# A change to a kernel

A Trainium2 kernel in raw Bass. Each change is traced through the code before it is run; then its result is given, and at the end why.

## The inputs

From the reference program:

~~~python
kernel_name = 'mk_flamingo_gated_d2_seqx_r4_202a75'
~~~

The reference program's inputs, by name, type and shape:

~~~text
x: float32 [4, 512, 256]
ctx_1024: float32 [4, 512, 256]
g_xattn: float32 [2]
g_ffn: float32 [2]
L0_xattn_Wq: float32 [256, 256]
L0_xattn_Wk: float32 [256, 256]
L0_xattn_Wv: float32 [256, 256]
L0_xattn_Wo: float32 [256, 256]
L0_ffn_w1s: float32 [256, 1024]
L0_ffn_w2s: float32 [256, 1024]
L0_ffn_w3s: float32 [1024, 256]
L0_ffn_W1: float32 [8, 256, 1024]
L0_ffn_W2: float32 [8, 256, 1024]
L0_ffn_W3: float32 [8, 1024, 256]
L0_ffn_Wg: float32 [256, 8]
L1_xattn_Wk: float32 [256, 256]
L1_xattn_Wv: float32 [256, 256]
L1_xattn_bv: float32 [256]
L1_xattn_Wq: float32 [256, 256]
L1_xattn_bq: float32 [256]
L1_xattn_Wo: float32 [256, 256]
L1_xattn_bo: float32 [256]
L1_ffn_W_exp: float32 [256, 1024]
L1_ffn_b_exp: float32 [1024]
L1_ffn_up_weights: float32 [10, 512, 2, 2]
L1_ffn_up_bias: float32 [1024]
L1_ffn_down_weights: float32 [10, 512, 2, 2]
L1_ffn_W_con: float32 [1024, 256]
L1_ffn_b_con: float32 [256]
L1_ffn_down_bias: float32 [256]
~~~

## The kernel

This version passes the check below. Parts that the changes do not touch are left out, as marked.

~~~python
from contextlib import ExitStack
import numpy as np
import concourse.bass as bass
from concourse import mybir
F32 = mybir.dt.float32
F32R = mybir.dt.float32r
I32 = mybir.dt.int32
U32 = mybir.dt.uint32
ALU = mybir.AluOpType
ACT = mybir.ActivationFunctionType
AX = mybir.AxisListType
P = 128
B, L, D = 4, 512, 256
T = B * L // P
TB = L // P
KD = D // P
# ... lines 17 to 19 left out
KF = F // P
NE = 8
NT = T + NE - 1
# ... lines 23 to 25 left out
U = 2 * P
# ... lines 27 to 34 left out
def build(nc, x, xT, ctxT, gates, wq0, wkv0, wo0, wg, wexp, wk1, wv1, wq1, wo1, bo1,
          weT, uplow, dnlow, high, cols, wc, bc, db, out):
    with ExitStack() as ctx:
# ... lines 38 to 69 left out
        BK = sb("BK", [P, KD])
        IDENT = sb("IDENT", [P, P])
# ... lines 72 to 92 left out
        ROWS = sb("ROWS", [P, 9 * D])
# ... lines 94 to 98 left out
        X2T = ROWS[:, 7 * D:9 * D].rearrange("p (r k t) -> p r k t", r=2, k=KD)
# ... lines 100 to 106 left out
        HA = sb("HA", [P, KF, P])
# ... lines 108 to 129 left out
        HBT = HA
# ... lines 131 to 142 left out
        PLACE = flatA[:, 2048:2048 + T * 2 * NT].rearrange("p (t n) -> p t n", t=T)
        after_place = 2048 + T * 2 * NT
        TOPS = flatA[:, after_place:after_place + T * (NT + 1)].rearrange("p (t n) -> p t n", t=T)
        HERE = flatV[:, KF * D:KF * D + T * P].rearrange("p (t m) -> p t m", t=T)
# ... lines 147 to 191 left out
        BVB = HA[:, 0:KD, :]
        BVO = BIAS[:, 0, :]
        WEFFL = [G[:, :], HA[:, :, :].rearrange("p k t -> p (k t)")]
# ... lines 195 to 206 left out
        PB = [ctx.enter_context(nc.psum_tensor(f"bank{i}", [P, 512], F32)) for i in range(8)]
# ... lines 208 to 226 left out
        oh_ok h1_done h2_done gelu_done mult_done y_done y_added av_prod av_half recip""".split()
# ... lines 228 to 309 left out
        def tile(n):
            return n // 2, n % 2
        def first(jp, n):
            return isinstance(jp[0], int) and num(jp) < n
# ... lines 314 to 343 left out
        FOLD = [PB[n] for n in (1, 2, 3, 4)]
# ... lines 345 to 349 left out
        def _(sp):
# ... lines 351 to 401 left out
            sp.wait_ge(s["y_done"], T)
# ... lines 403 to 429 left out
        def _(gp):
# ... lines 431 to 456 left out
            done = [0]
            def run(ins):
                done[0] += 1
                ins.then_inc(pool, 1)
            def settle():
                gp.wait_ge(pool, done[0])
# ... lines 463 to 538 left out
            fetch(0)
            fetch(1)
            def high(n, m, width, stage, at):
                for q in range(4):
                    c0, c1, cf = high_pair(n, stage, q)
                    settle()
                    for i, (src, k) in enumerate(((c0, 0), (c1, 1), (c0, 2), (c1, 3))):
                        run(gp.tensor_scalar(TMPH[:, i, 0:width], m[:, src, :], cf[k], 1.0, ALU.mult, ALU.mult))
                    settle()
                    run(gp.tensor_tensor(m[:, c0, :], TMPH[:, 0, 0:width], TMPH[:, 1, 0:width], ALU.add))
                    run(gp.tensor_tensor(m[:, c1, :], TMPH[:, 2, 0:width], TMPH[:, 3, 0:width], ALU.add))
                    if at + q < NT:
                        fetch(at + q)
            fetch(2)
            fetch(3)
            fetch(4)
            fetch(5)
            gp.wait_ge(c_in, 16 * 5)
            gp.wait_ge(late_in, 16 * 4)
            gp.wait_ge(z_first, 6 * 4)
            for i, st in enumerate(reversed(range(HIGH - 1))):
                high(1, Z, D, st, 6 + 4 * i)
            settle()
            gp.nop().then_inc(z_high, 1)
            gp.wait_ge(rt_sb, KF)
            for st in range(HIGH):
                high(0, RT, W1P, st, 14 + 4 * st)
            settle()
            run(gp.tensor_tensor(BH[:, :], RT[:, :, D], UPB, ALU.add))
            settle()
            gp.nop().then_inc(rt_high, 1)
            for r in range(2):
                gp.wait_ge(ys_out[r], 16 * ((NT + 1 - r) // 2))
            def gather(u):
                if u >= 2:
                    gp.wait_ge(x2_added, u - 1)
                for q in range(2):
                    t = 2 * u + q
                    gp.indirect_dma_start(out=YG[:, t % TB, :], out_offset=None, in_=ys,
                                          in_offset=bass.IndirectOffsetOnAxis(ap=POS[:, t:t + 1], axis=0))\
                        .then_inc(gathered[u % 2], 16)
            def roots(u, at, eps, rstd):
                gp.wait_ge(c[eps], u + 1)
                gp.tensor_tensor(RS[:, at:at + 2], VE[:, at:at + 2], spread(MHALF[:, :], 1, 2), ALU.pow)\
                    .then_inc(c[rstd], 1)
            gp.wait_ge(pos_ready, 1)
            gather(0)
            gather(1)
            roots(0, 0, "c_eps", "c_rstd")
            roots(1, 0, "c_eps", "c_rstd")
            gather(2)
            roots(0, 2, "d_eps", "d_rstd")
            roots(2, 0, "c_eps", "c_rstd")
            for u in range(1, UNITS):
                if u + 2 < UNITS:
                    gather(u + 2)
                if u + 2 < UNITS:
                    roots(u + 2, 0, "c_eps", "c_rstd")
                roots(u, 2, "d_eps", "d_rstd")
        @block.tensor
        def _(pe):
            def product(dst, lhs, rhs, chunks, signal=None):
                for k in range(chunks):
                    last = pe.matmul(dst, lhs(k), rhs(k), start=(k == 0), stop=(k == chunks - 1))
                if signal is not None:
                    last.then_inc(signal, 1)
            def parts(dst, lhs, rhs, chunks, signal=None):
                for k in range(chunks):
                    (lh, ll), (rh, rl) = lhs(k), rhs(k)
                    for n, (a, b) in enumerate(((lh, rh), (lh, rl), (ll, rh))):
                        last = pe.matmul(dst, f32r(a), f32r(b), start=(k == 0 and n == 0),
                                         stop=(k == chunks - 1 and n == 2))
                if signal is not None:
                    last.then_inc(signal, 1)
            def flip(bank, src, signal, n=KD):
                for k in range(n):
                    last = pe.transpose(bank[:, k * P:(k + 1) * P], src[:, k * P:(k + 1) * P], IDENT[:, :])
                last.then_inc(signal, 1)
            pe.nop().then_inc(slot_uses, 1)
            pe.wait_ge(consts, 6)
# ... lines 619 to 634 stand in the diff
                if first(t3, 1):
                    pe.wait_ge(wg_in, 48)
                    pe.wait_ge(slot_in[2], 16)
                else:
                    pe.wait_ge(s["x2T_sb"], n3)
                flip(PB[3], AO[:, :], s["aT_done"])
            def out_rows(t3):
                n3 = num(t3)
                pe.wait_ge(s["aT_sb"], n3 + 1)
# ... lines 644 to 655 stand in the diff
            def gate(t3):
                pe.wait_ge(s["x2T_sb"], num(t3) + 1)
                product(PB[5][:, 0:NE], lambda k: X2T[:, t3[1], k, :], lambda k: WG[:, k, :], KD, s["gate_done"])
            def step(of):
                t0, t3, t4 = of(0), of(3), of(4)
                if t3 is not None:
                    attended(t3)
                if t4 is not None:
                    up_half(t4, 1)
                if t3 is not None:
                    out_rows(t3)
                if t0 is not None and first(t0, 1):
                    warm(PB[0], 8)
                    pe.wait_ge(exact, 6)
                    pe.wait_ge(wq_in, 16)
                    product(PB[5][:, 0:D], lambda k: rounded(ONES[:, :]), lambda k: WQ0[:, k, :], KD,
                            s["early_ps"])
                    pe.wait_ge(w_in, 32)
                    product(PB[6][:, 0:D], lambda k: CTX[:, 0, k, :], lambda k: WKV0[:, k, 0:D], KD, s["early_ps"])
                    pe.wait_ge(s["wq_ready"], 1)
                    queries(t0)
                    product(PB[4][:, D:2 * D], lambda k: CTX[:, 0, k, :], lambda k: WKV0[:, k, D:2 * D], KD,
                            s["kv_done"])
                elif t0 is not None:
                    n = num(t0)
                    pe.wait_ge(tile_in[t0[1]], 48 * t0[0] + 48)
                    pe.wait_ge(s["kv_sb"], n)
                    product(PB[4][:, :], lambda k: CTX[:, t0[1], k, :], lambda k: WKV0[:, k, :], KD,
                            s["kv_done"])
                    if t4 is None:
# ... lines 686 to 695 stand in the diff
                    gate(t3)
                    up_half(t3, 0)
                if t0 is not None and first(t0, 2) and not first(t0, 1):
                    fold_up()
            def warm(bank, n):
                for _ in range(n):
                    pe.matmul(bank[:, 0:P], IDENT[:, :], IDENT[:, :], start=True, stop=True)
            def queries(t0):
                pe.wait_ge(tile_in[t0[1]], 48 * t0[0] + 48)
                if not first(t0, 1):
                    pe.wait_ge(s["qk_prod"], num(t0))
                product(PB[1][:, 0:D], lambda k: XT[t0[1]][:, k, :], lambda k: WQ0[:, k, :], KD, s["q_done"])
            def pair_products():
                pe.wait_ge(c_in, 16 * 5)
                for bank, a, b in ((PB[6], WQ1, WK1), (PB[7], WV1, WO1)):
                    for m in range(KD):
                        product(bank[:, m * D:(m + 1) * D], lambda k: a[:, k, m * P:(m + 1) * P], lambda k: b[:, k, :],
                                KD, pair_ps if m == KD - 1 else None)
                for m in range(KD):
                    product(PB[2][:, m:m + 1], lambda k: WK1[:, k, m * P:(m + 1) * P], lambda k: BQ[:, k:k + 1], KD,
                            pair_ps if m == KD - 1 else None)
            def fold_up():
                pe.wait_ge(pair_sb, 3)
                pe.wait_ge(bvb_ready, KD)
                product(PB[2][:, 0:D], lambda k: BVB[:, k, :], lambda k: WO1[:, k, :], KD, pair_ps)
                pe.wait_ge(e_up, 1)
                pe.wait_ge(we_in, 16)
                for m in range(KF):
                    if m >= 2:
                        pe.wait_ge(rt_sb, m - 1)
                    product(PB[6 + m % 2][:, 0:W1P], lambda k: GROW[:, 1, m * P:(m + 1) * P],
                            lambda k: WET[:, m, :], 1, rt_ps)
                pe.wait_ge(rt_sb, KF)
                pe.wait_ge(pair_sb, 4)
            def ranks():
                pe.wait_ge(exact, 6)
                pe.wait_ge(s["oh_ok"], 1)
                pe.matmul(PB[1][:, 0:T * NE], f32r(ABOVE[:, :]), f32r(OH[:, :, :].rearrange("p t e -> p (t e)")),
                          start=True, stop=False)
                for t in range(T - 1):
                    last = pe.matmul(PB[1][:, (t + 1) * NE:T * NE].rearrange("p (t e) -> p t e", e=NE),
                                     f32r(ONES[:, :]), f32r(spread(OH[:, t:t + 1, :], 1, T - 1 - t)),
                                     start=False, stop=(t == T - 2))
                last.then_inc(rank_ps, 1)
                pe.matmul(PB[4][:, 0:T * NE], f32r(ONES[:, :]), f32r(OH[:, :, :].rearrange("p t e -> p (t e)")),
                          start=True, stop=True).then_inc(rank_ps, 1)
            def inverse():
                for t in range(T):
                    if t % 8 == 0:
                        pe.wait_ge(here_ok, 3 + t // 8)
                    last = pe.matmul(PB[4][:, 0:2 * NT], f32r(HERE[:, t, :]), f32r(PLACE[:, t, :]),
                                     start=(t == 0), stop=(t == T - 1))
                last.then_inc(rank_ps, 1)
# ... lines 749 to 771 stand in the diff
                return [pe.value_load(TAB[0:1, r, n:n + 1], min_val=lo, max_val=hi)
                        for r, (lo, hi) in enumerate([(0, SLOTS - 1)] + SLOTS * [(16, 64)])]
            held_for = {}
            def expert_flip(t0):
# ... lines 776 to 782 stand in the diff
                    pe.wait_ge(e["sT_lo"], n)
                pe.wait_ge(xs_in[t0[1]], 16 * t0[0] + 16)
# ... lines 785 to 793 stand in the diff
                        pe.wait_ge(e["sT_lo"], n + 1)
                        pe.wait_ge(e["w1_lo"], n - SPLIT1 + 1)
                        parts(PB[2][:, :], lambda k: (XSTH[t1[1]][:, k, :], XSTL[t1[1]][:, k, :]),
                              lambda k: (W1H[:, k, :], W1L[:, k, :]), KD, e["b_h1"])
                        continue
                    product(PB[1 + hf][:, :], lambda k: XST[:, t1[1], k, :],
                            lambda k: slot_part(slot, k * F + hf * 512, 512), KD, e["b_h1"])
                if t0 is not None:
                    if n == 0:
                        pe.wait_ge(tables, 1)
                    held_for[n + 1] = placed(n + 1)
                    expert_flip(t0)
                pe.wait_ge(e["sT_lo"], n + 1)
                for hf in range(2):
                    at = slice(hf * 512, (hf + 1) * 512)
                    pe.wait_ge(e["w2_lo"], 2 * n + hf + 1)
                    if not first(t1, 1):
                        pe.wait_ge(e["b_mult"], 2 * n + hf - 1)
                    parts(PB[3 + hf][:, :], lambda k: (XSTH[t1[1]][:, k, :], XSTL[t1[1]][:, k, :]),
                          lambda k: (W2H[:, k, at], up_low(n)[:, k, at]), KD, e["b_h2"])
            def expert_down(t2):
                n2 = num(t2)
                if not first(t2, 1):
                    pe.wait_ge(e["by_sb"], n2)
                w3h, w3l = down_parts(n2)
                for r in range(2):
                    pe.wait_ge(e["hT_lo"], 2 * n2 + r + 1)
                    pe.wait_ge(e["w3_lo"], 2 * n2 + r + 1)
                    for k in range(4 * r, 4 * r + 4):
                        for i, (a, b) in enumerate(((HBT, w3h), (HBT, w3l), (HBTL, w3h))):
                            last = pe.matmul(PB[7][:, 0:D], f32r(a[:, k, :]), f32r(b[:, k, :]),
                                             start=(k == 0 and i == 0), stop=(k == KF - 1 and i == 2))
                last.then_inc(slot_uses, 1)
            def fold_turn(n):
                k, m0 = n // 4, 2 * (n % 4)
                if n == 0:
                    pe.wait_ge(rt_high, 1)
                if n >= 4:
                    pe.wait_ge(wm_sb, n - 3)
                for h in range(2):
                    last = pe.transpose(FOLD[n % 4][:, h * P:(h + 1) * P],
                                        RT[:, m0 + h, k * P:(k + 1) * P], IDENT[:, :])
                last.then_inc(wm_ps, 1)
            def step_b(of):
                t0, t1, t2 = of(0), of(1), of(2)
                if t2 is not None:
                    n2 = num(t2)
                    for r in range(2):
                        pe.wait_ge(e["b_mult"], 2 * n2 + 1 + r)
                        if not first(t2, 1):
                            pe.wait_ge(e["hT_lo"], 2 * n2 + r - 1)
                        flip(PB[5 + r], HB[:, r * 512:(r + 1) * 512], e["hT_done"], 4)
                if t1 is not None:
                    expert_up(t1, t0)
                elif t0 is not None:
                    expert_flip(t0)
                if t2 is not None:
                    if n2 == NT - 1:
                        for n in range(4):
                            fold_turn(n)
                    expert_down(t2)
            sweep_b(step_b)
            def fill(use, make):
                bank, k, before = ring(*use)
                if before:
                    pe.wait_ge(ring_free[k], before)
                make(bank, ring_full[k])
            def flips(bank, at, u, ready, signal):
                for q in range(2):
                    pe.wait_ge(c[ready], 2 * u + q + 1)
                    for k in range(KD):
                        last = pe.transpose(bank[:, (KD * q + k) * P:(KD * q + k + 1) * P],
                                            XNC[:, at + q, k * P:(k + 1) * P], IDENT[:, :])
                last.then_inc(c[signal], 1)
            def queries(u):
                pe.wait_ge(c["c_xT_sb"], u + 1)
                def make(bank, full):
                    for m in range(KD):
                        at = slice(m * P, (m + 1) * P)
                        parts(bank[:, m * U:(m + 1) * U], lambda k: (WQK[k][:, at], WQKL[k][:, at]),
# ... lines 874 to 958 left out
            def last_rows():
                d = UNITS - 1
                banks = (PB[1], PB[3])
                def down_part(i):
                    pe.wait_ge(c["h_split"], 4 * d + i + 1)
                    for q in range(2):
                        at = slice(q * P, (q + 1) * P)
                        for k in (2 * i, 2 * i + 1):
                            for n, (a, b) in enumerate(((H4, MDN), (H4, MDNL), (H4L, MDN))):
                                last = pe.matmul(banks[q][:, 0:D], f32r(a[:, k, at]), f32r(b[:, k, :]),
                                                 start=(k == 0 and n == 0), stop=(k == KF - 1 and n == 2))
                        if i == 3:
                            last.then_inc(c["last_down"], 1)
                def down_around_flips(bank, full):
                    at = slice(P, 2 * P)
                    for k in range(KF):
                        if k == 2:
                            flips(PB[5], 2, d, "d_xn", "d_xT")
                        for n, (a, b) in enumerate(((H4, MDN), (H4, MDNL), (H4L, MDN))):
                            last = pe.matmul(bank[:, 0:D], f32r(a[:, k, at]), f32r(b[:, k, :]),
                                             start=(k == 0 and n == 0), stop=(k == KF - 1 and n == 2))
                    last.then_inc(full, 1)
# ... lines 981 to 988 left out
            def fold(i):
                def make(bank, full):
                    for h in range(2):
                        m = 2 * i + h
                        product(bank[:, h * D:(h + 1) * D], lambda k: EC[:, m * P:(m + 1) * P],
# ... lines 994 to 1014 left out
        def _(act):
            def gelu(t4, hf):
                n = 2 * num(t4) + hf
                act.wait_ge(s["h1_done"], n + 1)
                if not first(t4, 1):
                    act.wait_ge(s["mult_done"], n - 1)
                act.activation(G[:, hf * 512:(hf + 1) * 512], PB[6][:, :], ACT.Gelu).then_inc(s["gelu_done"], 1)
# ... lines 1022 to 1045 left out
            def normal_rows(t3):
                act.wait_ge(s["x2T_done"], num(t3) + 1)
                act.activation(X2T[:, t3[1], :, :].rearrange("p k t -> p (k t)"), PB[3][:, 0:D], ACT.Copy)\
# ... lines 1049 to 1068 left out
            def step(of):
                t0, t1, t3, t4 = of(0), of(1), of(3), of(4)
                if t4 is not None:
                    gelu(t4, 0)
# ... lines 1073 to 1076 left out
                if t4 is not None:
                    gelu(t4, 1)
# ... lines 1079 to 1324 left out
        def _(dve):
# ... lines 1326 to 1407 left out
            def add_shared(t4):
                n4 = num(t4)
                dve.wait_ge(s["y_done"], n4 + 1)
                dve.scalar_tensor_tensor(X[:, n4, :], PB[2][:, 0:D], TG[:, 2:3], X[:, n4, :],
                                         ALU.mult, ALU.add).then_inc(s["y_added"], 1)
            def step(of):
                t0, t1, t2, t3, t4 = of(0), of(1), of(2), of(3), of(4)
# ... lines 1415 to 1418 left out
                if t4 is not None:
                    mult(t4, 0)
# ... lines 1421 to 1424 left out
                if t4 is not None:
                    mult(t4, 1)
# ... lines 1427 to 1446 left out
                if t4 is not None:
                    add_shared(t4)
# ... lines 1449 to 1492 left out
            def mult(t, hf):
                n = 2 * num(t) + hf
                dve.wait_ge(s["gelu_done"], n + 1)
                dve.wait_ge(s["h2_done"], n + 1)
                dve.tensor_tensor(HA[:, 4 * hf:4 * hf + 4, :].rearrange("p k t -> p (k t)"),
                                  PB[7][:, :], G[:, hf * 512:(hf + 1) * 512], ALU.mult)\
                    .then_inc(s["mult_done"], 1)
# ... lines 1500 to 1648 left out
            def lower(lo, value, high, done):
                dve.tensor_tensor(f32r(lo), value, rounded(high), ALU.subtract).then_inc(done, 1)
# ... lines 1651 to 1698 left out
            def lower_queries(u):
                bank, k, _ = ring("queries", u)
                dve.wait_ge(c["q_high"], KD * u + KD)
                for m in range(KD):
                    last = dve.scalar_tensor_tensor(f32r(QTL[:, m, :]), bank[:, m * U:(m + 1) * U], BK[:, m:m + 1],
                                                    rounded(QT[:, m, :]), ALU.add, ALU.subtract)
                last.then_inc(ring_free[k], 1)
# ... lines 1706 to 1901 left out
~~~

## The check

Each version is built for the chip and then run in the instruction-level simulator with its race detector on. The run must end, and the outputs must be finite and agree with the reference within bounds. A version can fail by a data race, a semaphore race, a deadlock, NaN or inf, wrong values, a read of memory that it has not written, or a refusal by the build. The simulator fills memory that was never written with NaN and refuses most reads of bytes that still belong to an earlier tile. The race detector takes semaphore waits and drains, with what follows from them, as order. Queue order serves between TensorE's matmuls and transposes, except in the row-tile case below; on another engine it does not order a compute instruction's write after an earlier compute instruction's read, whatever the distance. It also counts as data races, when nothing orders them, two engines on one PSUM bank and 32-partition quadrant, reads included; two matmuls from different row tiles of one tiling mode into one bank and quadrant; and two Pool instructions in which different Q7 cores both read or both write the same 16 partitions, the cores being counted from each operand's start partition. A wait on an engine's compute instruction covers its earlier compute instructions. Most reads of SBUF or PSUM bytes last written under another tensor's name are refused, padding included.

## Change 1, to the kernel above

~~~diff
--- before.py
+++ after.py
@@ -619,16 +619,17 @@
             W1 = SLOT[:, 2, 0:KD * F].rearrange("p (k f) -> p k f", k=KD)
             W2 = SLOT[:, 2, KD * F:2 * KD * F].rearrange("p (k f) -> p k f", k=KD)
             W3 = SLOT[:, 2, 2 * KD * F:WS].rearrange("p (c d) -> p c d", c=KF)
-            def up_half(t3, hf):
+            def up_half(t3, hf, start=0, stop=8):
                 n = 2 * num(t3) + hf
-                for bank, w, done, free in ((PB[6], W1, "h1_done", "gelu_done"),
-                                            (PB[7], W2, "h2_done", "mult_done")):
-                    if not (first(t3, 1) and hf == 0):
+                for i in range(start, stop):
+                    bank, w, done, free = ((PB[6], W1, "h1_done", "gelu_done"),
+                                           (PB[7], W2, "h2_done", "mult_done"))[i // 4]
+                    q = i % 4
+                    m = 4 * hf + q
+                    if q == 0 and not (first(t3, 1) and hf == 0):
                         pe.wait_ge(s[free], n)
-                    for q in range(4):
-                        m = 4 * hf + q
-                        product(bank[:, q * P:(q + 1) * P], lambda k: w[:, k, m * P:(m + 1) * P],
-                                lambda k: X2T[:, t3[1], k, :], KD, s[done] if q == 3 else None)
+                    product(bank[:, q * P:(q + 1) * P], lambda k: w[:, k, m * P:(m + 1) * P],
+                            lambda k: X2T[:, t3[1], k, :], KD, s[done] if q == 3 else None)
             def attended(t3):
                 n3 = num(t3)
                 pe.wait_ge(s["a_ready"], n3 + 1)
@@ -644,12 +645,18 @@
                 if not first(t3, 1):
                     pe.wait_ge(s["lg_sb"], n3)
                 product(PB[5][:, 0:D], lambda k: AT[:, k, :], lambda k: WO0[:, k, :], KD, s["o_done"])
-            def down_rows(t4):
+            def down_rows(t4, start=0, stop=KF):
                 n4 = num(t4)
-                pe.wait_ge(s["mult_done"], 2 * n4 + 2)
-                if not first(t4, 1):
-                    pe.wait_ge(s["y_added"], n4)
-                product(PB[2][:, 0:D], lambda k: HA[:, k, :], lambda k: W3[:, k, :], KF, s["y_done"])
+                for k in range(start, stop):
+                    if k == 0:
+                        pe.wait_ge(s["mult_done"], 2 * n4 + 1)
+                        if not first(t4, 1):
+                            pe.wait_ge(s["y_added"], n4)
+                    if k == 4:
+                        pe.wait_ge(s["mult_done"], 2 * n4 + 2)
+                    last = pe.matmul(PB[2][:, 0:D], HA[:, k, :], W3[:, k, :], start=(k == 0), stop=(k == KF - 1))
+                if stop == KF:
+                    last.then_inc(s["y_done"], 1)
             def normal_rows(t3):
                 pe.wait_ge(s["xn2_ready"], 3 * num(t3) + 3)
                 flip(PB[3], XH[:, t3[1], :], s["x2T_done"])
@@ -686,10 +693,13 @@
                         queries(t0)
                     if first(t0, 2):
                         pair_products()
+                last_step = t4 is not None and t0 is None
                 if t4 is not None:
-                    down_rows(t4)
+                    down_rows(t4, 0, 6 if last_step else KF)
                 if t3 is not None:
                     normal_rows(t3)
+                if last_step:
+                    down_rows(t4, 6)
                 if t0 is not None and t4 is not None:
                     queries(t0)
                 if t3 is not None:
@@ -749,23 +759,27 @@
             def drain():
                 a, b, c = tile(T - 3), tile(T - 2), tile(T - 1)
                 attended(b)
+                up_half(a, 1, 0, 1)
                 out_rows(b)
-                up_half(a, 1)
+                up_half(a, 1, 1)
                 normal_rows(b)
+                down_rows(a, 0, 2)
                 gate(b)
-                down_rows(a)
-                up_half(b, 0)
+                down_rows(a, 2)
+                up_half(b, 0, 0, 7)
                 attended(c)
+                up_half(b, 0, 7)
                 out_rows(c)
                 up_half(b, 1)
                 normal_rows(c)
+                down_rows(b, 0, 1)
                 gate(c)
-                down_rows(b)
+                down_rows(b, 1)
                 ranks()
                 up_half(c, 0)
                 up_half(c, 1)
                 inverse()
-                down_rows(c)
+                down_rows(c, 0, 7)
             sweep_a(pe, step)
             drain()
             def placed(n):
@@ -776,7 +790,6 @@
                 n = num(t0)
                 if first(t0, 1):
                     pe.wait_ge(slot_in[0], 16)
-                    pe.wait_ge(s["y_added"], T)
                 else:
                     for k in range(SLOTS):
                         pe.wait_ge(slot_in[k], held_for[n][1 + k])
@@ -785,9 +798,13 @@
                 flip(PB[0], XS[:, t0[1], :], e["sT_done"])
             def expert_up(t1, t0):
                 n = num(t1)
+                if n == 0:
+                    down_rows(tile(T - 1), 7)
                 slot = held_for.pop(n)[0] if n else 0
                 pe.wait_ge(e["sT_sb"], n + 1)
                 for hf in range(2):
+                    if n == 0 and hf:
+                        pe.wait_ge(s["y_added"], T)
                     if not first(t1, 1):
                         pe.wait_ge(e["b_gelu"], 2 * n + hf - 1)
                     if hf and n >= SPLIT1:
~~~

### Trace

1. Hunks in order.
- `up_half` gains `start, stop`. Pieces 0–3 are PB[6]/W1 and 4–7 are PB[7]/W2, with waits on `gelu_done`/`mult_done` and increments of `h1_done`/`h2_done`.
- `down_rows` gains `start, stop`. Its `mult_done` wait splits into 2n+1 at k=0 and 2n+2 at k=4, it writes PB[2], and it signals `y_done` only if `stop == KF`.
- `step`: `last_step` splits the down product 6+2 around `normal_rows` (PB[3]).
- `drain`: pieces of up and down are interleaved with `attended`, `normal_rows` and `gate`. The last call is `down_rows(c, 0, 7)`.
- `expert_flip` loses the wait `y_added >= T`.
- `expert_up` at n=0 issues chunk 7 first, and waits `y_added >= T` before hf=1.

2. Constants: B·L/P = 2048/128 gives T=16. KF is 8, since `HA[:, 4*hf:4*hf+4]` with hf 0,1 fills it. KD=2.

3. `up_half` default, i=0..7: i=0 picks PB[6], q=0, and waits `gelu_done >= n`. i=3 increments `h1_done`. i=4 picks PB[7], q=0, and waits `mult_done >= n`. i=7 increments `h2_done`. For the first tile with hf=0 both waits are skipped, as before. The lambdas use m and w within the same iteration, so late binding does no harm. A split at 1 or 7 loses no wait, as waits sit at 0 and 4.

4. `down_rows` default: k=0 waits for HA[0:4], which `mult(t,0)` writes with increment 2n+1. k=4 waits 2n+2, covering HA[4:8] from `mult(t,1)`. The halves match the slices. `start` holds only for k=0 and `stop` only for k=7, so the group is one accumulation. The partial calls (0,6)+(6,8), (0,2)+(2,8), (0,1)+(1,8) and (0,7)+(7,8) each cover every k once, and `y_done` rises once per tile.

5. Does anything clear PB[2]'s written bits in a gap? The Trainium skill's PSUM page says a first matmul clears the bits of its own bank × quadrants. The gaps write PB[3] (`normal_rows`), PB[5] (`gate`) and PB[0] (`expert_flip`). None is PB[2], so the partial sum survives.

6. Is HA overwritten before the late chunks read it? In `last_step`, chunks 6,7 of tile 12 precede `up_half(t3, 0)`. `mult(13,0)` needs `h2_done >= 27`, raised after them. In the drain, `down_rows(a, 2)` precedes `up_half(b, 0, 0, 7)`, and `down_rows(b, 1)` precedes both halves of c. Matmuls complete in order, so those increments cover the reads. In phase b, `HBT = HA` is fed by `hT_done`, raised by flips in a step with t2, later than chunk 7 in the queue.

7. Drain with a=13, b=14, c=15. `up_half(a, 1, 0, 1)` waits `gelu_done >= 27`, that is `gelu(13,0)`, whose `h1_done` 27 came from the previous `up_half(t3, 0)`. Moving this before `out_rows(b)` matches the order in `step`, where `up_half(t4, 1)` precedes `out_rows(t3)`. `down_rows(a, 0, 2)` needs `mult_done >= 27`, already demanded by `up_half(a, 1, 1)` at i=4. It also needs `y_added >= 13`, that is `add_shared(12)`, whose `y_done` 13 was issued in the last step.

8. `up_half(b, 0, 0, 7)` then `attended(c)`: `h2_done` 29 now comes after the wait for `a_ready >= 16`. Could Vector put `mult(b,0)` before the attention result of c? In `step` the queue has `attended(t3)` ahead of `up_half(t4, 1)`, but the drain order on Vector is left out. The printed lines show no cycle; this place stays open.

9. `last_step`: `normal_rows(13)` waits `xn2_ready`, while `y_done` 13 now comes after it. A cycle would need Vector to run `add_shared(12)` before the rows of tile 13. In the printed step `add_shared(t4)` stands after a stretch of twenty omitted lines. Those lines are unseen, so neither order is shown.

10. `down_rows(b, 0, 1)` before `gate(c)`: `up_half(b, 1)` already asked `mult_done >= 29`. `y_added >= 14` rests on `y_done` 14 from `down_rows(a, 2)`, long issued. Nothing printed makes that add need the gate of c.

11. `down_rows(c, 0, 7)` waits `mult_done >= 31` and `>= 32`, with `y_added >= 15`. Chunk 7 follows in `expert_up` with n=0. Before it the queue has `tables >= 1`, `slot_in[0] >= 16` and `xs_in[0] >= 16`. If any of these needed `y_done >= 16`, all would stop. `sp.wait_ge(s["y_done"], T)` exists. The load it guards is left out, though W3 in SLOT[:, 2] gives it a natural purpose. Whether the first XS load stands behind it, or Vector computes the tables after `add_shared(15)`, is also unseen. The rank products, which would feed those tables, are issued before the down product.

12. Which orders did the removed wait give? The flip writes PB[0], which `add_shared` does not touch. `xs_in[0]` plausibly follows from routing of all tokens, though its producer is left out. PB[1] at hf=0 last held the ranks; its Vector reader used to be ordered by `y_added`. That order now rests on `tables`, `xs_in` and `mult_done >= 32`. Positions derive from ranks, so the reader would come before them.

13. PB[2] at hf=1: the last reader is `add_shared(15)`, and `pe.wait_ge(s["y_added"], T)` now stands right before that write. Chunk 7 is on the same queue ahead of it, so this wait can be met. PB[3] and PB[4] are written by the later b_h2 loop, also behind the wait.

14. G: the first phase-b gelu may write G while `mult(15,1)` reads it? The Tensor queue waited `mult_done >= 32` at k=4 before raising b_h1, so the read is finished.

15. W3[:, 7] for chunk 7 lies in SLOT[:, 2]. The printed sp wait on `y_done >= T` counts chunk 7, since `y_done` 16 is raised only there. `tile(T - 1)` gives (7, 1), so num is 15 and `first` is false, as in the drain. All shapes are unchanged and legal.

16. Weighing: no printed line shows a fault. The riskiest new access is the b_h1 write to PB[2] at hf=1, closed by `pe.wait_ge(s["y_added"], T)`. The main residual risk is a deadlock, if the tables or the first XS load stand behind `y_done >= 16`, or if Vector orders steps 8 or 9 unfavourably. The forecast is a pass.

Verdict before the run: it passes the check (chance of passing: 66 in 100).

### Result

The version passed the check.

## Why change 1 passed

A near version deadlocked:

~~~text
DeadlockException: Deadlock detected!
simulate(): machine quiescent with 10 timeline(s) still parked — deadlock:
  Core 0: PE waits for DVE, DVE waits for PE.
  The program has branches, so an instruction said to be still to come may never run.
  Core 0: PE is stuck at I-1570 (EventSemaphore, just before kernel.py:615): y_added (Sem154) is 15 and must be >= 16. DVE I-8965 (TensorScalarPtr, kernel.py:1427) would add 1, but DVE is stuck at it.
  Core 0: DVE is stuck at I-8965 (TensorScalarPtr, kernel.py:1427): y_done (Sem153) is 15 and must be >= 16. PE I-1573 (Matmult, kernel.py:657) would add 1, but comes 3 instructions after I-1570, where PE is stuck.
[cut]
~~~

From that version to this one:

~~~diff
--- before.py
+++ after.py
@@ -791,5 +791,4 @@
                 if first(t0, 1):
                     pe.wait_ge(slot_in[0], 16)
-                    pe.wait_ge(s["y_added"], T)
                 else:
                     for k in range(SLOTS):
@@ -805,4 +804,6 @@
                 pe.wait_ge(e["sT_sb"], n + 1)
                 for hf in range(2):
+                    if n == 0 and hf:
+                        pe.wait_ge(s["y_added"], T)
                     if not first(t1, 1):
                         pe.wait_ge(e["b_gelu"], 2 * n + hf - 1)
~~~

The fragile place is the handover of PB[2] from `down_rows(tile(T - 1), 7)` to the second half of the first expert product. `drain()` stops at `down_rows(c, 0, 7)`, so the sixteenth `y_done` comes only from chunk 7, at the head of `expert_up` for n = 0.

In the near version `expert_flip` still held `pe.wait_ge(s["y_added"], T)`, ahead of chunk 7 on the Tensor queue. Its run stopped there: `y_added` was 15 and had to reach 16, DVE I-8965 was stuck on `y_done` at 15, and the matmul that would raise it, I-1573, came 3 instructions after I-1570. The cycle follows from the code's in-order waits, and the message names both sides.

This version drops that wait and puts `if n == 0 and hf: pe.wait_ge(s["y_added"], T)` behind chunk 7. Chunk 7 can then issue, `add_shared(15)` runs, and the wait is met. It still stands before the first write of PB[2] at hf = 1, so Vector's read of `PB[2][:, 0:D]` is finished. Without it, that write and that read would share a bank with nothing printed here to order them (not run).

On a chip. No chip run of this version is shown, and a pass in the simulator leaves that open.

The trace in hindsight. The forecast was right. Step 13 decided it: the wait stands after chunk 7 and before the PB[2] write.

Step 11 is false in "Before it the queue has `tables >= 1`". In `expert_up`, `down_rows(tile(T - 1), 7)` comes first and `pe.wait_ge(tables, 1)` only after the hf loop. Step 12 is false for the same reason: "That order now rests on `tables`, `xs_in` and `mult_done >= 32`". The hf = 0 write to PB[1] precedes the `tables` wait, leaving, among others, `xs_in`, `sT_sb` and `mult_done >= 32`.

Steps 8, 9, 11 and 12 leaned on left-out lines. The pass settles, for the simulator, the doubts about the Vector order in 8 and 9, about loads behind `y_done` in 11, and about the PB[1] reader in 12.

To carry over. When the last piece of an accumulation is moved later on a queue, find every wait on that queue whose count depends on its signal: each must stand after the piece, and one of them, or another order after the reader of the sum, before the next write to the bank that this reader uses.
